# A change to a kernel

A Trainium2 kernel in raw Bass. Each change is traced through the code before it is run; then its result is given, and at the end why.

## The inputs

From the reference program:

~~~python
kernel_name = 'mk_conv_preact_d4_conv_nchw1024_r2_3c9fa2'
~~~

The reference program's inputs, by name, type and shape:

~~~text
x: float32 [8, 512, 32, 32]
L0_conv_conv_w: float32 [512, 537]
L0_conv_conv_b: float32 [512]
L1_conv_in_proj_w: float32 [1536, 512]
L1_conv_in_proj_b: float32 [1536]
L1_conv_dw_w: float32 [512, 1, 3]
L1_conv_dw_b: float32 [512]
L1_conv_dbc_w: float32 [34, 512]
L1_conv_dbc_b: float32 [34]
L1_conv_A_log: float32 [2, 8]
L1_conv_Dparam: float32 [2]
L1_conv_mobius: float32 [2, 4]
L1_conv_out_proj_w: float32 [512, 512]
L1_conv_out_proj_b: float32 [512]
L2_conv_weight: float32 [512, 512]
L2_conv_bias: float32 [512, 1]
L3_conv_weight: float32 [512, 512]
L3_conv_bias: float32 [512, 1]
~~~

## The kernel

This version passes the check below. Parts that the changes do not touch are left out, as marked.

~~~python
from contextlib import ExitStack
import numpy as np
import concourse.bass as bass
from concourse import mybir
F32, F16, I32 = mybir.dt.float32, mybir.dt.float16, mybir.dt.int32
ALU, ACT, AX = mybir.AluOpType, mybir.ActivationFunctionType, mybir.AxisListType
P = 128
B, C, H, W = 8, 512, 32, 32
N = H * W
KC = C // P
HALF = 512
NT = N // P
S, HEADS = 8, 2
DH = C // HEADS
J = 1 + 2 * S
ROW = DH + J
G = 16
T8 = 8
TAPS = 25
# ... lines 20 to 69 left out
    return at, np.concatenate(cols, axis=1)
def build(nc, d):
    at, packed = constants()
    with ExitStack() as ctx:
        def sb(name, shape, dt=F32):
            return ctx.enter_context(nc.sbuf_tensor(name, shape, dt))
        def sem(name):
            return ctx.enter_context(nc.semaphore(name))
        w_hi = {"L0": sb("w0_hi", [P, KC, C], F16), "in": sb("win_hi", [P, KC, 3 * C], F16),
                "L2": sb("w2_hi", [P, KC, C], F16), "L3": sb("w3_hi", [P, KC, C], F16)}
        w_lo = {"L0": sb("w0_lo", [P, KC, C], F16), "in": sb("win_lo", [P, KC, 3 * C], F16),
                "L2": sb("w2_lo", [P, KC, C], F16), "L3": sb("w3_lo", [P, KC, C], F16)}
# ... lines 82 to 85 left out
        def const(name):
            o, n = at[name]
            return cst[:, o:o + n]
        ident, upto, after, same8, after8 = map(const, ("ident", "upto", "after", "same8", "after8"))
# ... lines 90 to 92 left out
        odd = sb("odd", [P, KC * N])
        gate = sb("gate", [P, KC, N])
        res = sb("res", [P, KC, N])
        rows = sb("rows", [P, HEADS * NT * ROW])
        work = sb("work", [P, 2 * N])
        work2 = sb("work2", [P, 7 * DH])
# ... lines 99 to 109 left out
        minus_half = sb("minus_half", [P, 1])[:, :]
        par = sb("par", [P, 64])
        corr = sb("corr", [P, 2 * HALF], F16)
        rank = sb("rank", [P, HEADS, NT], I32)
        deq8 = sb("deq8", [P, HEADS, T8])
        amat = sb("amat", [P, HEADS, S])
        gdiag = sb("gdiag", [P, 2, NT])
# ... lines 117 to 120 left out
        odd_hi, odd_lo = pair(odd)
        conv_in = even[:, 0:KC * (N + 2)].rearrange("p (b n) -> p b n", b=KC)
        conv_out = res[:, 2:4, :]
        yscan = even[:, 0:KC * N].rearrange("p (h c d) -> p h c d", h=HEADS, c=NT)
        rows4 = rows[:, :].rearrange("p (h t r) -> p h t r", h=HEADS, t=NT)
        ytok = [rows[:, h * NT * ROW:h * NT * ROW + NT * DH].rearrange("p (t d) -> p t d", t=NT)
                for h in range(HEADS)]
        gram = rows[:, 0:NT * PITCH].rearrange("p (t w) -> p t w", t=NT)
        rnorm = rows[:, NT * PITCH:NT * PITCH + N + 2 * 64]
        rdiag = rows[:, NT * PITCH + N + 128:NT * PITCH + 2 * N + 128].rearrange("p (t k) -> p t k", t=NT)
        corr_tok = gate[:, 0, 0:NT * TAPS].rearrange("p (t k) -> p t k", t=NT)
        corr3 = gate[:, 1, 0:NT * 96].rearrange("p (t a k) -> p t a k", t=NT, a=3)
        xn = x_next[:, :, :].rearrange("p k n -> p (k n)")
        pfac, qfac, pT, qT = (xn[:, a * N:(a + 1) * N] for a in range(4))
        mmat = work[:, 0:N]
        diag = work[:, N:2 * N]
        normed = work[:, :].rearrange("p (b n) -> p b n", b=4)
        tmp = work2[:, 0:3 * HALF].rearrange("p (b n) -> p b n", b=3)
        hst = work2[:, :].rearrange("p (c d) -> p c d", c=7)
        bdbc_sb = sb("bdbc_sb", [P, HEADS * J])
        ps = [ctx.enter_context(nc.psum_tensor(f"bank{i}", [P, HALF], F32)) for i in range(8)]
# ... lines 142 to 150 left out
        d_scan = [nc.dram_tensor(f"d_scan{h}", (N, ROW), F32, kind="Internal").ap() for h in range(HEADS)]
        d_score = nc.dram_tensor("d_score", (P, HEADS * NT), F32, kind="Internal").ap()
        d_y = [nc.dram_tensor(f"d_y{h}", (N, DH), F32, kind="Internal").ap() for h in range(HEADS)]
        B0, BIN, BCONV, BOUT, BL2, BL3, TAP, WMAX, SCL, INV = 0, 4, 16, 20, 24, 28, 32, 44, 48, 52
# ... lines 155 to 163 stand in the diff
            yt_mm y_gate y_res silu2 half_in""".split()
# ... lines 165 to 171 stand in the diff
                   sp_dve=10, sp_act=2, row_ready=1, scattered0=16 * NT, scattered1=16 * NT, scanrows0=16, scanrows1=16,
                   fac_mv=8, fac_mm=2 * HEADS, fac_arg=3 * HEADS, fac_exp=3 * HEADS, fac_gam=HEADS, fac_pq=2 * HEADS,
# ... lines 174 to 179 stand in the diff
            if n or name in primed:
                eng.wait_ge(s[name], i * per[name] + n + primed.get(name, 0))
        def added(u):
            stg, v = divmod(u, 8)
            if stg == 3:
                return "res_pool", 12 + v + 1
            return ("res_pool", 4 * stg + v + 1) if v < 4 else ("res_dve", 4 * stg + v - 3)
        def add(eng, i, u, src, base):
# ... lines 188 to 192 left out
            eng.tensor_tensor(x[:, o, c], src[:, o, c], tmp[:, u % 3, :], ALU.add).then_inc(s[added(u)[0]], 1)
# ... lines 194 to 197 left out
            return (part,) + divmod(u, KC)
        block = ctx.enter_context(nc.Block())
        wsrc = {"L0": (d["w0t"], C), "in": (d["wint"], 3 * C), "L2": (d["w2t"], C), "L3": (d["w3t"], C)}
        flat = lambda t: t[:, :, :].rearrange("p k n -> p (k n)")
        stage = {"L0": flat(x)[:, 0:KC * C], "L2": flat(res)[:, KC * C:2 * KC * C], "L3": odd[:, 0:KC * C]}
        in_stage = [flat(gate)[:, 0:3 * C], flat(gate)[:, 3 * C:6 * C], flat(res)[:, 0:3 * C], rows[:, 0:3 * C]]
        wchunks = {}
        for name in ("L0", "L2", "L3"):
            wchunks[name] = [(k, stage[name][:, k * C:(k + 1) * C]) for k in range(KC)]
        wchunks["in"] = [(k, in_stage[k]) for k in range(KC)]
        corr_stage = flat(x)[:, KC * C:KC * C + C]
        score_row = odd[:, KC * C:KC * C + HEADS * N]
        cmp_row = rows[:, 2 * N:3 * N].rearrange("p (n t) -> p n t", t=NT)
# ... lines 211 to 217 stand in the diff
            def weights(name):
                src, n = wsrc[name]
                for k, v in wchunks[name]:
                    eng.dma_start(v, src[k * P:(k + 1) * P, :]).then_inc(s["w_in_" + name], 16)
            weights("L0")
# ... lines 223 to 231 stand in the diff
            eng.dma_start(w_out[:, :, :], d["woutt"].rearrange("(k p) o -> p k o", p=P)).then_inc(s["par_in"], 16)
            def image(i, last):
                wait(eng, "gram_ev", i, NT)
                wait(eng, "gram_pad", i, 5)
                eng.dma_start(d_gram.rearrange("t p w -> p t w"), gram).then_inc(s["gram_out"], 16)
                wait(eng, "gram_out", i, 16)
                for t in range(NT):
                    band = bass.AP(d_gram.tensor, d_gram.offset + t * P * PITCH, [[PITCH + 1, P], [W, 5], [1, 5]])
                    eng.dma_start(corr_tok[:, t, :].rearrange("p (r c) -> p r c", r=5), band).then_inc(s["gram_in"], 16)
                for h in range(HEADS):
                    wait(eng, f"scattered{h}", i, 16 * NT)
                    eng.dma_start(rows4[:, h], d_scan[h].rearrange("(c p) r -> p c r", p=P)).then_inc(s[f"scanrows{h}"], 16)
                for h in range(HEADS):
                    wait(eng, "y_ev", i, 4 * (h + 1))
                    eng.dma_start(d_y[h].rearrange("(c p) r -> p c r", p=P), yscan[:, h]).then_inc(s[f"y_out{h}"], 16)
                if not last:
                    wait(eng, "y_mm", i, 4 * HEADS)
                    for k in range(KC):
                        eng.dma_start(x_next[:, k, :], d["x"][bass.ds(i + 1, 1), k * P:(k + 1) * P, :].rearrange("a p n -> (a p) n")).then_inc(s["x_in"], 16)
# ... lines 251 to 257 stand in the diff
        @block.gpsimd
        def _(eng):
# ... lines 260 to 268 stand in the diff
                for k in range(KC):
                    wait(eng, "gn_var", i, 4 * g + k + 1)
                    eng.tensor_tensor(stat[:, k, 4:5], stat[:, k, 3:4], minus_half, ALU.pow).then_inc(s["gn_rstd"], 1)
            def low_part(i, n):
                wait(eng, "gn_hi", i, n + 1)
                wait(eng, "gn_norm", i, n + 1)
                c = slice(HALF, 2 * HALF)
                eng.tensor_tensor(even_lo[:, n % 4, c], normed[:, n % 4, :], even_hi[:, n % 4, c],
                                  ALU.subtract).then_inc(s["gn_split2"], 1)
# ... lines 278 to 290 stand in the diff
                wait(eng, "gemm_done", i, 8)
                eng.nop(nofuse=True)
                eng.memset(conv_in[:, :, 0:N + 2:N + 1], 0.0).then_inc(s["conv_pad"], 1)
                wait(eng, "row_ready", i, 1)
# ... lines 295 to 300 stand in the diff
                def diagonal(h):
                    wait(eng, "fac_8", i, 5 * h + 5)
                    wait(eng, "m_ev", i, 2 * h)
                    eng.tensor_tensor(diag.rearrange("p (c b t) -> p c b t", c=NT, t=T8),
                                      md8[:, :].rearrange("p (c t) -> p c t", c=NT).unsqueeze(2).broadcast_to([P, NT, 16, T8]),
                                      const("block16").unsqueeze(1).unsqueeze(3).broadcast_to([P, NT, 16, T8]),
                                      ALU.mult).then_inc(s["fac_diag"], 1)
                def gather(h):
# ... lines 309 to 311 left out
                    for t in range(NT):
                        eng.indirect_dma_start(ytok[h][:, t, :], None, d_y[h],
                                               bass.IndirectOffsetOnAxis(ap=rank[:, h, t:t + 1], axis=0)).then_inc(s[f"y_in{h}"], 16)
# ... lines 315 to 321 left out
                for u in range(16, 20):
                    add(eng, i, u, x, 40)
                rstd(i, 3)
                for u in range(24, 32):
                    if u == 28 and not last:
                        rstd(i + 1, 0)
# ... lines 328 to 334 stand in the diff
        def _(eng):
            act = eng.activation
            eng.dma_start(cst[:, :], d["cst"]).then_inc(s["cst_in"], 16)
            eng.dma_start(mob[:, 0:8], d["mob"].broadcast_to([P, 8])).then_inc(s["mob_in"], 16)
            for name, col, n in (("b0", B0, 4), ("bin", BIN, 12), ("bconv", BCONV, 4), ("bout", BOUT, 4),
                                 ("bl2", BL2, 4), ("bl3", BL3, 4)):
# ... lines 341 to 352 stand in the diff
            act(mob[:, 20:22], mob[:, 18:20], ACT.Sqrt).then_inc(s["p_sqrt"], 1)
            eng.wait_ge(s["p_score"], SCORES)
            eng.dma_start(d_score, score_col).then_inc(s["score_out"], 16)
            eng.wait_ge(s["score_out"], 16)
            eng.dma_start(score_row, d_score.rearrange("p q -> (p q)").unsqueeze(0).broadcast_to([P, HEADS * N])).then_inc(s["score_in"], 16)
            scale = lambda name: par[:, SCL + WI[name]:SCL + WI[name] + 1]
            eng.wait_ge(s["w_scl"], 4)
            for k, v in wchunks["L0"]:
# ... lines 361 to 374 stand in the diff
                c = slice(half * HALF, (half + 1) * HALF)
# ... lines 376 to 384 left out
                act(dst[:, k, c], src[:, k, c], ACT.Identity, bias=stat[:, k, 5:6], scale=stat[:, k, 4:5]).then_inc(s["gn_hi"], 1)
            def evac_res(i, u, base, bias, inv, func):
                half, o = divmod(u % 8, KC)
                wait(eng, "gemm_done", i, base + u % 8 + 1)
                if u >= 3:
                    wait(eng, added(u - 3)[0], i, added(u - 3)[1])
                bank = bank_of[base + u % 8]
                act(tmp[:, u % 3, :], ps[bank][:, :], func, bias=par[:, bias + o:bias + o + 1],
                    scale=inv).then_inc(s["gemm_evac"], 1)
            def inv(name):
                return par[:, INV + WI[name]:INV + WI[name] + 1]
            def evac_unit(i, q):
# ... lines 397 to 399 left out
                if part == 0:
                    dst = conv_in[:, o, 1 + half * HALF:1 + (half + 1) * HALF]
                else:
                    dst = (gate, res)[part - 1][:, o, c]
                col = BIN + (0, 8, 4)[part] + o
                act(dst, ps[bank_of[8 + q]][:, :], ACT.Silu, bias=par[:, col:col + 1], scale=inv("in")).then_inc(s["gemm_evac"], 1)
                if part == 1:
                    wait(eng, "gemm_evac", i, 8 + q + 1)
# ... lines 408 to 413 stand in the diff
                    if u >= 5:
                        hi(i, u0 // 8 + 1, u - 5, x)
# ... lines 416 to 426 stand in the diff
                evacs(i, 0, 0, B0, inv("L0"), ACT.Relu)
# ... lines 428 to 444 left out
                act(sm[:, 4, :], sm[:, 3, :], ACT.Exp, scale=-1.0).then_inc(s["sp_act"], 1)
# ... lines 446 to 449 left out
                for h in range(HEADS):
                    wait(eng, "fac_mm", i, 2 * h + 2)
                    act(gam[32 * h:32 * h + 8, :], ps[7][32 * h:32 * h + 8, 320:328], ACT.Exp,
                        scale=par[32 * h:32 * h + 8, 60:61]).then_inc(s["fac_gam"], 1)
# ... lines 454 to 457 left out
                    for half in range(2):
                        wait(eng, "fac_tp", i, 4 * h + half + 1)
                        act(pT[:, half * HALF:(half + 1) * HALF], ps[3 + half][:, :], ACT.Copy,
                            scale=const("keep")[:, h:h + 1]).then_inc(s["fac_ptq"], 1)
                    for half in range(2):
                        wait(eng, "fac_tp", i, 4 * h + half + 3)
                        act(qT[:, half * HALF:(half + 1) * HALF], ps[5 + half][:, :], ACT.Copy).then_inc(s["fac_ptq"], 1)
                    filler(1 + h)
                    for j in range(4):
                        wait(eng, "y_mm", i, 4 * h + j + 1)
                        act(yscan[:, h, 2 * j:2 * j + 2, :], ps[3 + j % 2][:, :].rearrange("p (c d) -> p c d", c=2),
                            ACT.Copy).then_inc(s["y_ev"], 1)
# ... lines 470 to 483 left out
            def tok_evac(i, k):
                wait(eng, "tok_mm", i, k + 1)
                for half in range(2):
# ... lines 487 to 493 stand in the diff
        def _(eng):
# ... lines 495 to 501 stand in the diff
            eng.wait_ge(s["p_abcd"], 2)
            c = 1
            TT(mob[:, 16:18], mob[:, 16:18], mob[:, 18:20], ALU.subtract).then_inc(s["p_score"], 1)
            eng.wait_ge(s["p_score"], 1)
            STT(mob[:, 18:20], mob[:, 16:18], -1.0, mob[:, 16:18], ALU.mult, ALU.max).then_inc(s["p_score"], 1)
            eng.wait_ge(s["p_score"], 2)
            TS(mob[:, 18:20], mob[:, 18:20], 0.001, None, ALU.max).then_inc(s["p_abcd"], 1)
            eng.wait_ge(s["p_sqrt"], 1)
            eng.reciprocal(mob[:, 22:24], mob[:, 20:22]).then_inc(s["p_score"], 1)
            c = 3
            eng.wait_ge(s["p_score"], c)
            for h in range(HEADS):
                TS(mob[:, 8 + 4 * h:12 + 4 * h], mob[:, 4 * h:4 * h + 4], mob[:, 22 + h:23 + h], None, ALU.mult).then_inc(s["p_score"], 1)
                c += 1
            eng.wait_ge(s["p_score"], c)
# ... lines 517 to 543 left out
            def maxima(name, views, col):
                eng.wait_ge(s["w_in_" + name], 16 * len(views) if name != "L0" else 16 * (KC + 3))
                for n, v in enumerate(views):
                    ins = eng.tensor_reduce(wmax[:, col + n:col + n + 1], v, AX.X, ALU.max, apply_absolute_value=True)
                    ins.then_inc(s["w_max"], 1)
            def scales(first, n, rnd):
                eng.wait_ge(s["w_maxt"], rnd + 1)
                eng.tensor_reduce(par[0:n, 62:63], ps[7][0:n, 0:P], AX.X, ALU.max).then_inc(s["w_maxr"], 1)
                eng.wait_ge(s["w_maxr"], 2 * rnd + 1)
                TS(par[0:n, WMAX:WMAX + n], ident[0:n, 0:n], par[0:n, 62:63], None, ALU.mult).then_inc(s["w_maxr"], 1)
                eng.wait_ge(s["w_maxb"], rnd + 1)
                scl = par[:, SCL + first:SCL + first + n].bitcast(I32)
                invs = par[:, INV + first:INV + first + n].bitcast(I32)
                eng.tensor_copy(par[:, SCL + first:SCL + first + n], ps[7][:, 0:n]).then_inc(s["w_scl"], 1)
                eng.wait_ge(s["w_scl"], 4 * rnd + 1)
                TS(scl, scl, 0x7F800000, None, ALU.bitwise_and).then_inc(s["w_scl"], 1)
                eng.wait_ge(s["w_scl"], 4 * rnd + 2)
                TS(invs, scl, float(14 << 23), float(-(13 << 23)), ALU.max, ALU.add).then_inc(s["w_scl"], 1)
                eng.wait_ge(s["w_scl"], 4 * rnd + 3)
                TS(scl, invs, -1.0, float(254 << 23), ALU.mult, ALU.add).then_inc(s["w_scl"], 1)
                eng.wait_ge(s["w_scl"], 4 * rnd + 4)
            def low(name, k, v):
                return STT(w_lo[name][:, k, :], v, par[:, SCL + WI[name]:SCL + WI[name] + 1], w_hi[name][:, k, :],
                           ALU.mult, ALU.subtract)
            maxima("L0", [v for _, v in wchunks["L0"]] + [corr_stage], 0)
# ... lines 569 to 586 stand in the diff
                b, _, raw, _ = stats_of(g)
                if g == 0:
                    eng.wait_ge(s["x_in"], (i + 1) * per["x_in"])
                else:
                    name, n = added(8 * (g - 1) + 4 * half + k)
                    wait(eng, name, i, n)
                eng.bn_stats(b[:, k, half, :], src[:, k, half * HALF:(half + 1) * HALF]).then_inc(s[raw], 1)
            def gn_a(i, g, k, src):
# ... lines 595 to 601 left out
                STT(st[:, k, 1:2], st[:, k, 0:1], st[:, k, 0:1], st[:, k, 1:2],
                    ALU.mult, ALU.add).then_inc(s["gn_stat"], 1)
            def gn_b(i, g, k):
                q = 4 * g + k
                _, st, _, _ = stats_of(g)
# ... lines 607 to 609 left out
                STT(st[:, k, 2:3], st[:, k, 0:1], st[:, k, 0:1], st[:, k, 1:2],
                    ALU.mult, ALU.subtract).then_inc(s["gn_neg"], 1)
                wait(eng, "gn_neg", i, q + 1)
                TS(st[:, k, 3:4], st[:, k, 2:3], -1.0, EPS, ALU.mult, ALU.add).then_inc(s["gn_var"], 1)
            def gn_c(i, g, n, src):
                half, k = divmod(n, KC)
                _, st, _, _ = stats_of(g)
# ... lines 617 to 660 left out
            def first_norm(i):
# ... lines 662 to 672 left out
                for n in range(4, 8):
# ... lines 674 to 729 stand in the diff
                wait(eng, "gram_row", i, 2)
                for t in range(NT):
# ... lines 732 to 737 stand in the diff
                   ALU.mult).then_inc(s["corr_msk"], 1)
                for half in range(2):
# ... lines 740 to 745 stand in the diff
                    wait(eng, "conv_pad", i, 1)
# ... lines 747 to 749 left out
                    w = [par[:, TAP + 3 * k + j:TAP + 3 * k + j + 1] for j in range(3)]
                    TS(dst, src[:, 1:N + 1], w[1], par[:, BCONV + k:BCONV + k + 1], ALU.mult, ALU.add).then_inc(s["conv_mac"], 1)
                    wait(eng, "conv_mac", i, 3 * k + 1)
                    STT(dst, src[:, 0:N], w[0], dst, ALU.mult, ALU.add).then_inc(s["conv_mac"], 1)
                    wait(eng, "conv_mac", i, 3 * k + 2)
                    STT(dst, src[:, 2:N + 2], w[2], dst, ALU.mult, ALU.add).then_inc(s["conv_mac"], 1)
# ... lines 756 to 766 left out
                TS(v(5), v(4), 1.0, None, ALU.add).then_inc(s["sp_dve"], 1)
                wait(eng, "sp_dve", i, 2)
                TS(v(7), v(5), -1.0, None, ALU.add).then_inc(s["sp_dve"], 1)
                wait(eng, "sp_dve", i, 3)
                TS(v(3), v(7), 0.0, None, ALU.is_equal).then_inc(s["sp_dve"], 1)
                wait(eng, "sp_dve", i, 4)
                wait(eng, "sp_act", i, 2)
                TT(v(7), v(7), v(3), ALU.add).then_inc(s["sp_dve"], 1)
                TT(v(6), v(6), v(3), ALU.add).then_inc(s["sp_dve"], 1)
                wait(eng, "sp_dve", i, 6)
                eng.reciprocal(v(5), v(7)).then_inc(s["sp_dve"], 1)
# ... lines 778 to 781 left out
                STT(z, z, 0.0, v(6), ALU.max, ALU.add).then_inc(s["sp_dve"], 1)
                wait(eng, "sp_dve", i, 10)
                for h in range(HEADS):
# ... lines 785 to 790 stand in the diff
                    wait(eng, "yt_mm", i, k + 1)
                    wait(eng, "silu2", i, 8)
                    wait(eng, "gemm_evac", i, 32)
                    for half in range(2):
                        c = slice(half * HALF, (half + 1) * HALF)
                        TT(gate[:, k, c], ps[yt_banks[k][half]][:, :], gate[:, k, c], ALU.mult).then_inc(s["y_gate"], 1)
                        wait(eng, "y_gate", i, 2 * k + half + 1)
                        TT(gate[:, k, c], gate[:, k, c], res[:, k, c], ALU.add).then_inc(s["y_res"], 1)
# ... lines 799 to 804 left out
            def scan_vec(i, h):
# ... lines 806 to 812 left out
                TT(mv[:, 0], dtg, left.unsqueeze(1).broadcast_to([P, NT, G]), ALU.mult).then_inc(s["fac_mv"], 1)
                TT(mv[:, 1], dtg, right.unsqueeze(1).broadcast_to([P, NT, G]), ALU.mult).then_inc(s["fac_mv"], 1)
# ... lines 815 to 830 left out
                TT(q4, q4, cst_c.unsqueeze(2).broadcast_to([P, NT, G, S]), ALU.mult).then_inc(s["fac_pq"], 1)
# ... lines 832 to 835 left out
                TT(a8, a8, wgt.unsqueeze(2).broadcast_to([P, NT, T8, S]), ALU.mult).then_inc(s["fac_8"], 1)
                wait(eng, "fac_8", i, 5 * h + 2)
                wait(eng, "fac_diag", i, h)
                eng.tensor_reduce(md8[:, :], arg8[:, :, :], AX.X, ALU.add).then_inc(s["fac_8"], 1)
                wait(eng, "fac_8", i, 5 * h + 3)
                m8 = md8[:, :].rearrange("p (c t) -> p c t", c=NT)
                TT(m8, m8, const("within8").unsqueeze(1).broadcast_to([P, NT, T8]), ALU.mult).then_inc(s["fac_8"], 1)
                wait(eng, "fac_8", i, 5 * h + 4)
                TT(m8, m8, deq8[:, h, :].unsqueeze(1).broadcast_to([P, NT, T8]), ALU.add).then_inc(s["fac_8"], 1)
                hp = slice(32 * h, 32 * h + 8)
                for c in range(NT - 1):
# ... lines 847 to 850 left out
                    else:
                        wait(eng, "h_st", i, 7 * h + c)
                        STT(hst[hp, c, :], hst[hp, c - 1, :], gam[hp, c:c + 1], inc, ALU.mult, ALU.add).then_inc(s["h_st"], 1)
                wait(eng, "fac_diag", i, h + 1)
                for half in range(2):
# ... lines 856 to 862 stand in the diff
        def _(eng):
# ... lines 864 to 875 stand in the diff
                    wait(eng, "gn_got", i, 4 * g + k)
                if g == 2 and k == 0:
                    wait(eng, "gemm_evac", i, 36)
                mm(gn_ps, const("group_mean"), (st if g else st_next)[:, k, 0:2], True, True).then_inc(s["gn_sum"], 1)
            def passes(wname, his, los, o, half, k, bank, start, stop):
                c = slice(half * HALF, (half + 1) * HALF)
# ... lines 882 to 898 left out
                            gn_sum(i, g, 3)
# ... lines 900 to 905 stand in the diff
                    a, z = (64 if t == 0 else 0), (WIN - 64 if t == NT - 1 else WIN)
                    tok, win = slice(t * P, (t + 1) * P), slice(t * P - 64 + a, t * P - 64 + z)
                    for k in range(KC):
# ... lines 909 to 914 stand in the diff
                    for k in chunks:
                        passes("L0", even_hi, even_lo, o, half, k, bank_of[u], k == 0, False)
                def corr_part(u):
                    half, o = divmod(u, KC)
                    mm(ps[bank_of[u]][:, :], w_corr[0:96, o * P:(o + 1) * P], corr[0:96, half * HALF:(half + 1) * HALF],
# ... lines 920 to 922 left out
                wait(eng, "gram_rd", i, 1)
                for half in range(2):
                    wait(eng, "gram_row", i, half)
                    mm(ps[7][:, :], const("ones"), rdiag[:, 4 * half:4 * half + 4, :].rearrange("p t k -> p (t k)"),
                       True, True).then_inc(s["gram_rb"], 1)
                main(2)
                wait(eng, "gram_ev", i, NT)
                for u in (3, 4, 5, 6):
                    main(u)
                wait(eng, "corr_msk", i, 1)
                wait(eng, "gram_pad", i, 5)
                wait(eng, "gram_row", i, 2)
                for half in range(2):
                    wait(eng, "corr_lo", i, half)
# ... lines 937 to 1087 left out
                eng.wait_ge(s["w_lo_rest"], 2 * KC)
                stage_gemm(2, 40, lambda n: wait(eng, "gn_split", i, split_n(2, n)), lambda u, k: split_part(2, u, k))
# ... lines 1090 to 1096 stand in the diff
def kernel(**inputs):
    import concourse.bacc as bacc
    from concourse.bass_utils import run_bass_kernel_spmd as run
    g = {k: np.asarray(v) for k, v in inputs.items()}
    _, packed = constants()
    cols = lambda b: b.reshape(-1, P).T
    conv_w = g["L0_conv_conv_w"]
    alog = g["L1_conv_A_log"]
# ... lines 1105 to 1130 left out
~~~

## The check

Each version is built for the chip and then run in the instruction-level simulator with its race detector on. The run must end, and the outputs must be finite and agree with the reference within bounds. A version can fail by a data race, a semaphore race, a deadlock, NaN or inf, wrong values, a read of memory that it has not written, or a refusal by the build. The simulator fills memory that was never written with NaN and refuses most reads of bytes that still belong to an earlier tile.

## Change 1, to the kernel above

~~~diff
--- before.py
+++ after.py
@@ -155,9 +155,9 @@
         WI = {"L0": 0, "in": 1, "L2": 2, "L3": 3}
         names = """w_in_L0 w_in_in w_in_L2 w_in_L3 w_hi_L0 w_hi_in w_hi_L2 w_hi_L3 w_lo_L0 w_lo_in w_lo_rest
             w_sc_in w_max w_maxc w_maxt w_maxr w_maxb w_scl w_corrz mob_in par_in cst_in score_out score_in
-            p_abcd p_sqrt p_count a_neg p_score p_rank a_in a_exp
+            p_abcd p_sqrt p_count p_zero a_neg p_score p_rank a_in a_exp
             x_in x_out gn_raw gn_raw0 gn_stat gn_sum gn_got gn_var gn_neg gn_rstd gn_bias gn_hi gn_norm gn_split gn_split2
-            gram_mm gram_d gram_sqrt gram_r gram_rd gram_rb gram_row gram_ev gram_pad gram_out gram_in corr_msk corr_t corr_cp corr_lo
+            gram_mm gram_d gram_pow gram_r gram_rd gram_rb gram_row gram_ev gram_pad gram_out gram_in corr_msk corr_t corr_cp corr_lo
             gemm_done gemm_evac res_pool res_dve
             conv_pad conv_mac conv_act tok_mm tok_ev dbc_mm sp_z sp_dve sp_act row_ready scattered0 scattered1 scanrows0 scanrows1
             fac_mv fac_mm fac_arg fac_exp fac_gam fac_pq fac_8 fac_diag fac_tp fac_ptq mm_m m_ev dh_mm h_st y_mm y_ev y_out0 y_out1 y_in0 y_in1
@@ -165,7 +165,7 @@
         s = {n: sem(n) for n in names}
         per = dict(x_in=16 * KC, x_out=16 * KC, gn_raw=36, gn_raw0=12, gn_stat=16, gn_sum=16, gn_got=16, gn_var=16, gn_neg=16, gn_rstd=16,
                    gn_bias=16, gn_hi=32, gn_norm=32, gn_split=28, gn_split2=4,
-                   gram_mm=NT, gram_d=NT, gram_sqrt=1, gram_r=2, gram_rd=1, gram_rb=2, gram_row=2, gram_ev=NT,
+                   gram_mm=NT, gram_d=NT, gram_pow=1, gram_r=1, gram_rd=1, gram_rb=2, gram_row=2, gram_ev=NT,
                    gram_pad=5, gram_out=16, gram_in=16 * NT, corr_msk=1, corr_t=2, corr_cp=2, corr_lo=2,
                    gemm_done=56, gemm_evac=56, res_pool=20, res_dve=12,
                    conv_pad=1, conv_mac=3 * KC, conv_act=KC, tok_mm=KC, tok_ev=KC, dbc_mm=1, sp_z=2,
@@ -174,6 +174,7 @@
                    fac_8=5 * HEADS, fac_diag=HEADS, fac_tp=4 * HEADS, fac_ptq=4 * HEADS, mm_m=2 * HEADS,
                    m_ev=2 * HEADS, dh_mm=4 * HEADS, h_st=7 * HEADS, y_mm=4 * HEADS, y_ev=4 * HEADS,
                    y_out0=16, y_out1=16, y_in0=16 * NT, y_in1=16 * NT, yt_mm=KC, y_gate=2 * KC, y_res=2 * KC, silu2=8)
+        CMP_STEPS = 3 * NT + 2 * NT - 2 + 1
         SCORES = 5 + 2 * 14
         primed = {"x_out": 16}
         def wait(eng, name, i, n):
@@ -211,7 +212,8 @@
         cmp_tile = rows[:, 3 * N:3 * N + 2 * P].rearrange("p (b n) -> p b n", b=2)
         score_col = md8[:, 0:HEADS * NT]
         counts = sm[:, 0:3, :]
-        mob = sb("mob", [P, 24])
+        mob = sb("mob", [P, 40])
+        rank_sum = sb("rank_sum", [P, HEADS * NT])
         wmax = sb("wmax", [P, 17])
         @block.sync
         def _(eng):
@@ -223,9 +225,9 @@
             eng.wait_ge(s["w_corrz"], 1)
             for r in range(3):
                 eng.dma_start(corr_stage[32 * r:32 * r + TAPS, :], d["wct"]).then_inc(s["w_in_L0"], 16)
-            weights("in")
             for k in range(KC):
                 eng.dma_start(x_next[:, k, :], d["x"][0, k * P:(k + 1) * P, :]).then_inc(s["x_in"], 16)
+            weights("in")
             weights("L2")
             weights("L3")
             eng.dma_start(w_dbc[:, :, :], d["wdbct"].rearrange("(k p) o -> p k o", p=P)).then_inc(s["par_in"], 16)
@@ -251,7 +253,8 @@
                 for k in range(KC):
                     wait(eng, added(28 + k)[0], i, added(28 + k)[1])
                     eng.dma_start(d["out"][bass.ds(i, 1), k * P:(k + 1) * P, :].rearrange("a p n -> (a p) n"), x[:, k, :]).then_inc(s["x_out"], 16)
-            with eng.Fori(0, B - 1) as i:
+            image(0, False)
+            with eng.Fori(1, B - 1) as i:
                 image(i, False)
             image(B - 1, True)
             eng.wait_ge(s["x_out"], B * per["x_out"] + primed["x_out"])
@@ -260,9 +263,6 @@
             eng.sem_inc(s["x_out"], primed["x_out"])
             eng.memset(corr_stage, 0.0).then_inc(s["w_corrz"], 1)
             eng.memset(minus_half, -0.5).then_inc(s["half_in"], 1)
-            for n, (k, v) in enumerate(wchunks["in"]):
-                eng.wait_ge(s["w_hi_in"], n + 1)
-                eng.tensor_tensor(w_lo["in"][:, k, :], v, w_hi["in"][:, k, :], ALU.subtract).then_inc(s["w_lo_in"], 1)
             eng.wait_ge(s["half_in"], 1)
             def rstd(i, g):
                 stat = st if g else st_next
@@ -278,13 +278,19 @@
             rstd(0, 0)
             for n in range(4, 8):
                 low_part(0, n)
-            eng.wait_ge(s["p_rank"], 1)
             def image(i, last):
+                first = isinstance(i, int) and i == 0
                 eng.memset(gram[:, :, 0:2], 0.0).then_inc(s["gram_pad"], 1)
                 eng.memset(gram[:, :, 2 + WIN:PITCH], 0.0).then_inc(s["gram_pad"], 1)
                 eng.memset(gram[:, 0, 2:2 + 64], 0.0).then_inc(s["gram_pad"], 1)
                 eng.memset(gram[:, NT - 1, 2 + WIN - 64:2 + WIN], 0.0).then_inc(s["gram_pad"], 1)
                 eng.memset(corr3[:, :, :, TAPS:], 0.0).then_inc(s["gram_pad"], 1)
+                wait(eng, "gram_r", i, 1)
+                eng.tensor_tensor(gdiag[:, 0, :], gdiag[:, 1, :], minus_half.broadcast_to([P, NT]), ALU.pow).then_inc(s["gram_pow"], 1)
+                if first:
+                    for n, (k, v) in enumerate(wchunks["in"]):
+                        eng.wait_ge(s["w_hi_in"], n + 1)
+                        eng.tensor_tensor(w_lo["in"][:, k, :], v, w_hi["in"][:, k, :], ALU.subtract).then_inc(s["w_lo_in"], 1)
                 for u in range(4):
                     add(eng, i, u, x_next, 0)
                 rstd(i, 1)
@@ -295,6 +301,9 @@
                 wait(eng, "tok_ev", i, KC)
                 eng.nop(nofuse=True)
                 for h in range(HEADS):
+                    if first:
+                        eng.wait_ge(s["p_rank"], h + 1)
+                        eng.nop(nofuse=True)
                     for t in range(NT):
                         eng.indirect_dma_start(d_scan[h], bass.IndirectOffsetOnAxis(ap=rank[:, h, t:t + 1], axis=0),
                                                rows4[:, h, t, :], None).then_inc(s[f"scattered{h}"], 16)
@@ -328,7 +337,8 @@
                     add(eng, i, u, x, 48)
                     if u >= 28 and not last:
                         low_part(i + 1, u - 24)
-            with eng.Fori(0, B - 1) as i:
+            image(0, False)
+            with eng.Fori(1, B - 1) as i:
                 image(i, False)
             image(B - 1, True)
         @block.scalar
@@ -341,12 +351,12 @@
                 eng.dma_start(par[:, col:col + n], d[name]).then_inc(s["par_in"], 16)
             eng.dma_start(par[:, TAP:TAP + 3 * KC], d["taps"]).then_inc(s["par_in"], 16)
             eng.dma_start(bdbc_sb[:, :], d["bdbc"].broadcast_to([P, HEADS * J])).then_inc(s["par_in"], 16)
-            eng.dma_start(mob[:, 8:24], d["alog"].broadcast_to([P, 16])).then_inc(s["a_in"], 16)
+            eng.dma_start(mob[:, 24:40], d["alog"].broadcast_to([P, 16])).then_inc(s["a_in"], 16)
             eng.dma_start(par[:, 56:58], d["dpar"].broadcast_to([P, 2])).then_inc(s["a_in"], 16)
             for h in range(HEADS):
                 eng.dma_start(par[32 * h:32 * h + 8, 58:59], d["alog_col"][h]).then_inc(s["a_in"], 16)
             eng.wait_ge(s["a_in"], 64)
-            act(amat[:, :, :].rearrange("p h s -> p (h s)"), mob[:, 8:24], ACT.Exp).then_inc(s["a_exp"], 1)
+            act(amat[:, :, :].rearrange("p h s -> p (h s)"), mob[:, 24:40], ACT.Exp).then_inc(s["a_exp"], 1)
             for h in range(HEADS):
                 act(par[32 * h:32 * h + 8, 59:60], par[32 * h:32 * h + 8, 58:59], ACT.Exp).then_inc(s["a_exp"], 1)
             eng.wait_ge(s["p_abcd"], 3)
@@ -361,14 +371,6 @@
                 act(w_hi["L0"][:, k, :], v, ACT.Copy, scale=scale("L0")).then_inc(s["w_hi_L0"], 1)
             for r in range(3):
                 act(w_corr[32 * r:32 * r + 32, :], corr_stage[32 * r:32 * r + 32, :], ACT.Copy, scale=par[32 * r:32 * r + 32, SCL:SCL + 1]).then_inc(s["w_hi_L0"], 1)
-            eng.wait_ge(s["w_scl"], 8)
-            for n, (k, v) in enumerate(wchunks["in"]):
-                act(v, v, ACT.Copy, scale=scale("in")).then_inc(s["w_sc_in"], 1)
-                eng.wait_ge(s["w_sc_in"], n + 1)
-                act(w_hi["in"][:, k, :], v, ACT.Copy).then_inc(s["w_hi_in"], 1)
-            for name in ("L2", "L3"):
-                for k, v in wchunks[name]:
-                    act(w_hi[name][:, k, :], v, ACT.Copy, scale=scale(name)).then_inc(s["w_hi_" + name], 1)
             eng.wait_ge(s["par_in"], 16 * 10)
             def hi(i, g, n, src):
                 half, k = divmod(n, KC)
@@ -408,6 +410,15 @@
                     act(dst, dst, ACT.Silu).then_inc(s["silu2"], 1)
             for n in range(2 * KC):
                 hi(0, 0, n, x_next)
+            def late_weights():
+                eng.wait_ge(s["w_scl"], 8)
+                for n, (k, v) in enumerate(wchunks["in"]):
+                    act(v, v, ACT.Copy, scale=scale("in")).then_inc(s["w_sc_in"], 1)
+                    eng.wait_ge(s["w_sc_in"], n + 1)
+                    act(w_hi["in"][:, k, :], v, ACT.Copy).then_inc(s["w_hi_in"], 1)
+                for name in ("L2", "L3"):
+                    for k, v in wchunks[name]:
+                        act(w_hi[name][:, k, :], v, ACT.Copy, scale=scale(name)).then_inc(s["w_hi_" + name], 1)
             def evacs(i, u0, base, bias, scale, func):
                 for u in range(8):
                     evac_res(i, u0 + u, base, bias, scale, func)
@@ -416,11 +427,12 @@
                 for n in range(3, 8):
                     hi(i, u0 // 8 + 1, n, x)
             def image(i, last):
-                wait(eng, "gram_d", i, NT)
-                act(gdiag[:, 1, :], gdiag[:, 0, :], ACT.Sqrt).then_inc(s["gram_sqrt"], 1)
+                first = isinstance(i, int) and i == 0
                 for half in range(2):
                     wait(eng, "gram_rb", i, half + 1)
                     act(rnorm[:, 64 + half * HALF:64 + (half + 1) * HALF], ps[7][:, :], ACT.Copy).then_inc(s["gram_row"], 1)
+                if first:
+                    late_weights()
                 for half in range(2):
                     wait(eng, "corr_t", i, half + 1)
                     act(corr[0:96, half * HALF:(half + 1) * HALF], ps[7][0:96, :], ACT.Copy).then_inc(s["corr_cp"], 1)
@@ -487,7 +499,8 @@
                     ins = act(rows4[:, k // 2, 4 * half:4 * half + 4, (k % 2) * P:(k % 2) * P + P],
                               ps[tok_banks[k % 2][half]][:, :].rearrange("p (t c) -> p t c", t=4), ACT.Copy)
                 ins.then_inc(s["tok_ev"], 1)
-            with eng.Fori(0, B - 1) as i:
+            image(0, False)
+            with eng.Fori(1, B - 1) as i:
                 image(i, False)
             image(B - 1, True)
         @block.vector
@@ -495,7 +508,6 @@
             TT, TS, STT = eng.tensor_tensor, eng.tensor_scalar, eng.scalar_tensor_tensor
             eng.wait_ge(s["mob_in"], 16)
             eng.wait_ge(s["cst_in"], 16)
-            eng.wait_ge(s["a_exp"], 3)
             m = mob[:, 0:8].rearrange("p (h c) -> p h c", h=HEADS)
             TT(mob[:, 16:18], m[:, :, 0], m[:, :, 3], ALU.mult).then_inc(s["p_abcd"], 1)
             TT(mob[:, 18:20], m[:, :, 1], m[:, :, 2], ALU.mult).then_inc(s["p_abcd"], 1)
@@ -569,18 +581,12 @@
             eng.wait_ge(s["w_max"], 5)
             eng.tensor_reduce(par[:, 44:45], wmax[:, 0:5], AX.X, ALU.max).then_inc(s["w_maxc"], 1)
             scales(0, 1, 0)
-            maxima("in", [v for _, v in wchunks["in"]], 5)
             for n, (k, v) in enumerate(wchunks["L0"]):
                 eng.wait_ge(s["w_hi_L0"], n + 1)
                 low("L0", k, v).then_inc(s["w_lo_L0"], 1)
             eng.wait_ge(s["w_hi_L0"], KC + 3)
             STT(w_corr[64:96, :], corr_stage[64:96, :], par[64:96, SCL:SCL + 1], w_corr[64:96, :],
                 ALU.mult, ALU.subtract).then_inc(s["w_lo_L0"], 1)
-            maxima("L2", [v for _, v in wchunks["L2"]], 9)
-            maxima("L3", [v for _, v in wchunks["L3"]], 13)
-            eng.wait_ge(s["w_max"], 17)
-            eng.tensor_reduce(par[:, 44:47], wmax[:, 5:17].rearrange("p (w k) -> p w k", k=KC), AX.X, ALU.max).then_inc(s["w_maxc"], 1)
-            scales(1, 3, 1)
             def stats_of(g):
                 return (bn, st, "gn_raw", 12 * (g - 1)) if g else (bn_next, st_next, "gn_raw0", 0)
             def gn_stats(i, g, k, half, src):
@@ -674,56 +680,67 @@
                     gn_c(i, 0, n, x_next)
             first_stats(0)
             first_norm(0)
-            for name in ("L2", "L3"):
-                for n, (k, v) in enumerate(wchunks[name]):
-                    eng.wait_ge(s["w_hi_" + name], n + 1)
-                    low(name, k, v).then_inc(s["w_lo_rest"], 1)
-            TS(amat[:, :, :], amat[:, :, :], -1.0, None, ALU.mult).then_inc(s["a_neg"], 1)
-            TS(par[0:8, 60:61], par[0:8, 59:60], -1.0, None, ALU.mult).then_inc(s["a_neg"], 1)
-            TS(par[32:40, 60:61], par[32:40, 59:60], -1.0, None, ALU.mult).then_inc(s["a_neg"], 1)
-            for h in range(HEADS):
-                TS(deq8[:, h, :], const("eq8"), par[:, 56 + h:57 + h], None, ALU.mult).then_inc(s["a_neg"], 1)
-            eng.memset(counts, 0.0).then_inc(s["p_count"], 1)
-            eng.wait_ge(s["p_count"], 1)
-            eng.wait_ge(s["score_in"], 16)
-            row_scores = score_row.rearrange("p (n q) -> p n q", q=HEADS * NT)
-            c = 1
-            for h in range(HEADS):
+            def late_scales():
+                maxima("in", [v for _, v in wchunks["in"]], 5)
+                maxima("L2", [v for _, v in wchunks["L2"]], 9)
+                maxima("L3", [v for _, v in wchunks["L3"]], 13)
+                eng.wait_ge(s["w_max"], 17)
+                eng.tensor_reduce(par[:, 44:47], wmax[:, 5:17].rearrange("p (w k) -> p w k", k=KC), AX.X, ALU.max).then_inc(s["w_maxc"], 1)
+                scales(1, 3, 1)
+            def late_lows():
+                for name in ("L2", "L3"):
+                    for n, (k, v) in enumerate(wchunks[name]):
+                        eng.wait_ge(s["w_hi_" + name], n + 1)
+                        low(name, k, v).then_inc(s["w_lo_rest"], 1)
+                TS(amat[:, :, :], amat[:, :, :], -1.0, None, ALU.mult).then_inc(s["a_neg"], 1)
+                TS(par[0:8, 60:61], par[0:8, 59:60], -1.0, None, ALU.mult).then_inc(s["a_neg"], 1)
+                TS(par[32:40, 60:61], par[32:40, 59:60], -1.0, None, ALU.mult).then_inc(s["a_neg"], 1)
+                for h in range(HEADS):
+                    TS(deq8[:, h, :], const("eq8"), par[:, 56 + h:57 + h], None, ALU.mult).then_inc(s["a_neg"], 1)
+            def count_ranks(h):
+                c = CMP_STEPS * h
+                if h == 0:
+                    eng.memset(counts, 0.0).then_inc(s["p_zero"], 1)
+                    eng.wait_ge(s["p_zero"], 1)
+                    eng.wait_ge(s["score_in"], 16)
+                row_scores = score_row.rearrange("p (n q) -> p n q", q=HEADS * NT)
                 for t in range(NT):
                     q = NT * h + t
                     own = score_col[:, q:q + 1]
                     tile = row_scores[:, :, q]
-                    if c > 1:
+                    if c:
                         eng.wait_ge(s["p_count"], c)
                     STT(cmp_tile[:, 0, :], tile, own, after, ALU.is_equal, ALU.mult).then_inc(s["p_count"], 1)
-                    for a, (first, n, op) in enumerate(((NT * h, t, ALU.is_le), (q + 1, NT - 1 - t, ALU.is_lt))):
+                    c += 1
+                    for a, (start, n, op) in enumerate(((NT * h, t, ALU.is_le), (q + 1, NT - 1 - t, ALU.is_lt))):
                         if n > 0:
-                            others = row_scores[:, :, first:first + n]
-                            TS(cmp_row[:, :, first % NT:first % NT + n], others, own, 0.0, op, ALU.add,
+                            others = row_scores[:, :, start:start + n]
+                            TS(cmp_row[:, :, start % NT:start % NT + n], others, own, 0.0, op, ALU.add,
                                counts[:, a, q:q + 1]).then_inc(s["p_count"], 1)
                             c += 1
-                    c += 1
                     eng.wait_ge(s["p_count"], c)
                     STT(cmp_tile[:, 1, :], tile, own, cmp_tile[:, 0, :], ALU.is_lt, ALU.add).then_inc(s["p_count"], 1)
                     c += 1
                     eng.wait_ge(s["p_count"], c)
                     eng.tensor_reduce(counts[:, 2, q:q + 1], cmp_tile[:, 1, :], AX.X, ALU.add).then_inc(s["p_count"], 1)
                     c += 1
-            eng.wait_ge(s["p_count"], c)
-            eng.tensor_reduce(score_col, counts.rearrange("p a q -> p q a"), AX.X, ALU.add).then_inc(s["p_count"], 1)
-            eng.wait_ge(s["p_count"], c + 1)
-            eng.tensor_copy(rank[:, :, :].rearrange("p h t -> p (h t)"), score_col).then_inc(s["p_rank"], 1)
-            eng.wait_ge(s["p_rank"], 1)
+                eng.wait_ge(s["p_count"], c)
+                own = rank_sum[:, NT * h:NT * h + NT]
+                eng.tensor_reduce(own, counts[:, :, NT * h:NT * h + NT].rearrange("p a q -> p q a"), AX.X, ALU.add).then_inc(s["p_count"], 1)
+                assert c + 1 == CMP_STEPS * (h + 1)
+                eng.wait_ge(s["p_count"], c + 1)
+                eng.tensor_copy(rank[:, h, :], own).then_inc(s["p_rank"], 1)
             def image(i, last):
+                first = isinstance(i, int) and i == 0
+                if first:
+                    late_scales()
                 for t in range(NT):
                     wait(eng, "gram_mm", i, (t | 1) + 1)
                     eng.tensor_tensor_reduce(work[:, t * P:(t + 1) * P], gram_ps(t)[:, 64:64 + P], ident, 1.0, 0.0,
                                              ALU.mult, ALU.add, gdiag[:, 0, t:t + 1]).then_inc(s["gram_d"], 1)
-                wait(eng, "gram_sqrt", i, 1)
-                TS(gdiag[:, 1, :], gdiag[:, 1, :], 1e-12, None, ALU.max).then_inc(s["gram_r"], 1)
-                wait(eng, "gram_r", i, 1)
-                eng.reciprocal(gdiag[:, 0, :], gdiag[:, 1, :]).then_inc(s["gram_r"], 1)
-                wait(eng, "gram_r", i, 2)
+                wait(eng, "gram_d", i, NT)
+                TS(gdiag[:, 1, :], gdiag[:, 0, :], 1e-24, None, ALU.max).then_inc(s["gram_r"], 1)
+                wait(eng, "gram_pow", i, 1)
                 wait(eng, "yt_mm", i, 0)
                 TT(rdiag, ident.unsqueeze(1).broadcast_to([P, NT, P]),
                    gdiag[:, 0, :].unsqueeze(2).broadcast_to([P, NT, P]), ALU.mult).then_inc(s["gram_rd"], 1)
@@ -732,6 +749,8 @@
                     a, z = (64 if t == 0 else 0), (WIN - 64 if t == NT - 1 else WIN)
                     STT(gram[:, t, 2 + a:2 + z], gram_ps(t)[:, a:z], gdiag[:, 0, t:t + 1],
                         rnorm[:, t * P + a:t * P + z], ALU.mult, ALU.mult).then_inc(s["gram_ev"], 1)
+                if first:
+                    late_lows()
                 wait(eng, "gram_in", i, 16 * NT)
                 TT(corr3[:, :, :, 0:TAPS], corr_tok.unsqueeze(2).broadcast_to([P, NT, 3, TAPS]),
                    const("inside").rearrange("p (t k) -> p t k", t=NT).unsqueeze(2).broadcast_to([P, NT, 3, TAPS]),
@@ -740,6 +759,8 @@
                     wait(eng, "corr_cp", i, half + 1)
                     c = slice(half * HALF, (half + 1) * HALF)
                     TT(corr[32:64, c], ps[7][32:64, :], corr[32:64, c], ALU.subtract).then_inc(s["corr_lo"], 1)
+                if first:
+                    count_ranks(0)
                 adds_norm(i, 0, x_next, 0)
                 for k in range(KC):
                     wait(eng, "gemm_evac", i, 8 + 4 + k + 1)
@@ -785,6 +806,8 @@
                     ins = TT(rows4[:, h, :, DH + 1:DH + 1 + S], rows4[:, h, :, DH + 1:DH + 1 + S],
                              rows4[:, h, :, DH].unsqueeze(2).broadcast_to([P, NT, S]), ALU.mult)
                 ins.then_inc(s["row_ready"], 1)
+                if first:
+                    count_ranks(1)
                 for h in range(HEADS):
                     scan_vec(i, h)
                 for k in range(KC):
@@ -856,7 +879,8 @@
                     wait(eng, "mm_m", i, 2 * h + half + 1)
                     c = slice(half * HALF, (half + 1) * HALF)
                     TT(mmat[:, c], ps[3 + half][:, :], diag[:, c], ALU.add).then_inc(s["m_ev"], 1)
-            with eng.Fori(0, B - 1) as i:
+            image(0, False)
+            with eng.Fori(1, B - 1) as i:
                 image(i, False)
             image(B - 1, True)
         @block.tensor
@@ -864,12 +888,13 @@
             def mm(out, lhsT, rhs, start, stop, **kw):
                 return eng.matmul(out, lhsT, rhs, start=start, stop=stop, skip_group_check=True, **kw)
             eng.wait_ge(s["cst_in"], 16)
-            for rnd, n in enumerate((1, 3)):
+            def exchange(rnd, n):
                 eng.wait_ge(s["w_maxc"], rnd + 1)
                 eng.transpose(ps[7][0:n, 0:P], par[:, WMAX:WMAX + n], ident).then_inc(s["w_maxt"], 1)
                 eng.wait_ge(s["w_maxr"], 2 * rnd + 2)
                 mm(ps[7][:, 0:n], const("ones")[0:n, :], par[0:n, WMAX:WMAX + n], True, True).then_inc(s["w_maxb"], 1)
-            eng.wait_ge(s["w_scl"], 5)
+            exchange(0, 1)
+            eng.wait_ge(s["w_scl"], 1)
             def gn_sum(i, g, k):
                 wait(eng, "gn_stat", i, 4 * g + k + 1)
                 if g or k:
@@ -900,6 +925,7 @@
             for k in range(KC):
                 gn_sum(0, 0, k)
             def image(i, last):
+                first = isinstance(i, int) and i == 0
                 wait(eng, "gn_split", i, 4)
                 wait(eng, "gn_split2", i, 4)
                 for t in range(NT):
@@ -909,6 +935,8 @@
                         for n, (l, r) in enumerate(((even_hi, even_hi), (even_hi, even_lo), (even_lo, even_hi))):
                             ins = mm(gram_ps(t)[:, a:z], l[:, k, tok], r[:, k, win], k == 0 and n == 0, k == KC - 1 and n == 2)
                     ins.then_inc(s["gram_mm"], 1)
+                if first:
+                    exchange(1, 3)
                 eng.wait_ge(s["w_lo_L0"], KC + 1)
                 def main(u, chunks=range(KC)):
                     half, o = divmod(u, KC)
@@ -1090,7 +1118,8 @@
                 stage_gemm(3, 48, lambda n: wait(eng, "gn_split", i, split_n(3, n)), lambda u, k: split_part(3, u, k))
                 if not last:
                     wait(eng, "gemm_evac", i, 56)
-            with eng.Fori(0, B - 1) as i:
+            image(0, False)
+            with eng.Fori(1, B - 1) as i:
                 image(i, False)
             image(B - 1, True)
     return nc
~~~

### Trace

1. Diff, in order.
- Names: adds `p_zero`, replaces `gram_sqrt` by `gram_pow`, and cuts `gram_r` to 1 per image. `CMP_STEPS` is new.
- `mob` grows to 40 columns; `rank_sum` is added.
- Sync: the `x_next` loads move ahead of `weights("in")`. Every engine's loop becomes image 0, `Fori(1, B-1)`, last image.
- GpSimd: the `w_lo["in"]` block moves into image 0, after the `gram_pad` memsets and a new `pow`. The `p_rank` wait moves to the scatter.
- Scalar: `alog` goes to `mob[:, 24:40]`. `late_weights` runs in image 0 after `gram_row`. The Sqrt goes.
- Vector: `late_scales`, `late_lows`, `count_ranks(0)` and `count_ranks(1)` move into image 0, and the `a_exp` wait goes.
- Tensor: `exchange(1, 3)` moves after the gram matmuls, and the start-up wait falls from `w_scl` 5 to 1.

2. `CMP_STEPS`. Per head there are NT first STTs, NT second STTs and NT reductions, which is 24. The TS counts give two per t except one at t=0 and one at t=7, so 2*8-2 = 14. The final reduce adds 1. The sum is 39 = 24+16-2+1. The increments in the loop match c, and head 1 starts at c=39. The assert holds.

3. Gram diagonal. Vector waits `gram_d` NT and writes `gdiag[:, 1, :]` as max(diag, 1e-24). GpSimd waits `gram_r` 1, raises it to -0.5 into `gdiag[:, 0, :]` and increments `gram_pow`. Vector waits for 1 before `rdiag`. All of it is SBUF. The exponent `minus_half` is written under `half_in`, and `eng.wait_ge(s["half_in"], 1)` stays. max(sqrt(d),1e-12) and sqrt(max(d,1e-24)) are equal, so the value is kept.

4. `mob`. The alog columns now are 24:40 and the score scratch runs over 8:24, so the removed `a_exp` wait no longer guards an overlap there. Does `late_lows` read `amat` unordered? It first waits `w_hi_L3`, which Scalar increments after its own wait on `a_in` and its Exp instructions. No direct completion wait on `a_exp` remains in the printed lines, but Scalar's queue is strict FIFO and many instructions stand between. Minor beside what follows.

5. Exchange 1 and bank 7. Tensor waits `w_maxc` 2, transposes into `ps[7]`, waits `w_maxr` 4 and multiplies. Vector reads it in `scales(1, 3, 1)`. The next printed write to `ps[7]` is `gram_rb`, after `gram_rd` 1, which Vector issues after `scales` had waited on its `w_scl` 8. That closes for bank 7. The banks of the unprinted `main` calls before it are left out.

6. Does image 0 form a cycle? Vector's `late_scales` needs the sync loads and `exchange(1,3)`; Tensor gets there after `gram_mm`, which needs `gn_split` and `gn_split2` from the prologue. Vector then needs `gram_pow`, which GpSimd gives before its `w_hi_in` wait. Tensor gives `gram_rb`, Scalar copies and runs `late_weights`, and `w_scl` 8 is already there. Vector's `late_lows` and GpSimd's `w_lo_in` follow. `count_ranks(0)` gives `p_rank` 1, `count_ranks(1)` gives 2 after `row_ready`. No cycle appears in these lines.

7. Which bytes do the postponed `in` weights occupy? The stages are `in_stage = [flat(gate)[:, 0:3 * C], flat(gate)[:, 3 * C:6 * C], flat(res)[:, 0:3 * C], rows[:, 0:3 * C]]`, so chunk 3 sits in `rows[:, 0:1536]`, chunk 0 in gate 0:1536. `gram = rows[:, 0:NT * PITCH]` starts at the same column 0.

8. GpSimd now opens image 0 with `eng.memset(gram[:, :, 0:2], 0.0)`. Trip t=0 writes `rows[:, 0:2]`, inside chunk 3; the third memset writes `rows[:, 2:66]`. The fifth, into `corr3`, writes in `gate[:, 1, 0:768]`, flat columns from 1024 on, inside chunks 0 (1024:1536) and possibly chunk 1.

9. Does a wait order these memsets with the load of the stage? Before, GpSimd waited `w_hi_in` 1 to 4 and read every chunk in the subtraction first, then `p_rank`. Both waits are gone ahead of the memsets. What is left is `half_in`, `gn_var` and `gn_hi`/`gn_norm` in `rstd(0, 0)` and `low_part`, which rest on `x_in`, `gn_hi` also on Scalar's `par_in` wait. The `x_in` DMAs are now issued before `weights("in")`, and `w_in_in` is waited on only in `maxima("in", ...)` inside Vector's image 0. Nothing puts Vector's read of `rows[:, 0:1536]` before the memset. Vector's max reduction and GpSimd's write to `rows[:, 0:2]` are unordered. The suspicion stands.

10. More of the same. Vector's `gram[:, t, ...]` STTs (`gram_ev`) write chunk 3 while Scalar's `late_weights` scales it in place; no `w_hi_in` wait lies before them. Sync's `gram_in` DMA writes `corr_tok` in `gate[:, 0, 0:200]`, chunk 0, waiting only on `gram_ev`, `gram_pad` and `gram_out`.

11. `count_ranks(1)` writes `cmp_row = rows[:, 2N:3N]`, columns 2048:3072. `rows4` has ROW = 256+17 = 273, and head 1 starts at 8*273 = 2184. After `row_ready` those are live scan rows: head 1's are overwritten before their scatter, and head 0's tile 7 (1911:2184) may be in the scatter released by `p_rank` 1. A second race, and wrong rows besides.

12. Weighing. No build refusal or cycle is seen. Steps 8 and 9 come first in time and need no special schedule, since no wait connects the accesses. The overwritten weights and rows would give wrong values, but the race detector should report the unordered writes first. The forecast is a data race on `rows` or `gate` between GpSimd's opening memsets and the staged `in` weights.

Verdict before the run: it fails with a data race (chance of passing: 3 in 100).

### Result

The version failed with a data race.

~~~text
RaceCondition: Single-core race (core 0)
WRITE(rows) without proper synchronization with prior op READ(rows) which is DVE instruction #101, but this WRITE is only synchronized with DVE instructions through #97.
Prior Instruction I-2391 : DVE TensorReduce out=[dt.float32@wmax_set+8:[[17, 128], [1, 1]]] in=[dt.float32@rows_set:[[4368, 128], [1, 1536]]] op=AluOpType.max axis=AxisListType.X apply_absolute_value=True  update:S[w_max]++1
Current Instruction I-268 :  PL Memset out=[dt.float32@rows_set:[[4368, 128], [260, 8], [1, 2]]] mode=Const constant=0  update:S[gram_pad]++1
~~~

## Trying a fix

Steps 8 and 9 found it: Pool memset I-268 writes `rows` unordered after DVE reduction #101 (I-2391), Pool being synchronized only through #97. Steps 10 and 11 name the siblings. Disjoint staging keeps the late preparation; both rank counts must precede reuse of `odd` and `rows`.

~~~diff
--- before.py
+++ after.py
@@ -129,6 +129,6 @@
         rnorm = rows[:, NT * PITCH:NT * PITCH + N + 2 * 64]
         rdiag = rows[:, NT * PITCH + N + 128:NT * PITCH + 2 * N + 128].rearrange("p (t k) -> p t k", t=NT)
-        corr_tok = gate[:, 0, 0:NT * TAPS].rearrange("p (t k) -> p t k", t=NT)
-        corr3 = gate[:, 1, 0:NT * 96].rearrange("p (t a k) -> p t a k", t=NT, a=3)
+        corr_tok = gate[:, 3, 0:NT * TAPS].rearrange("p (t k) -> p t k", t=NT)
+        corr3 = gate[:, 3, NT * TAPS:NT * (TAPS + 96)].rearrange("p (t a k) -> p t a k", t=NT, a=3)
         xn = x_next[:, :, :].rearrange("p k n -> p (k n)")
         pfac, qfac, pT, qT = (xn[:, a * N:(a + 1) * N] for a in range(4))
@@ -202,5 +202,6 @@
         flat = lambda t: t[:, :, :].rearrange("p k n -> p (k n)")
         stage = {"L0": flat(x)[:, 0:KC * C], "L2": flat(res)[:, KC * C:2 * KC * C], "L3": odd[:, 0:KC * C]}
-        in_stage = [flat(gate)[:, 0:3 * C], flat(gate)[:, 3 * C:6 * C], flat(res)[:, 0:3 * C], rows[:, 0:3 * C]]
+        in_stage = [flat(gate)[:, 0:3 * C], flat(gate)[:, 3 * C:6 * C], flat(res)[:, 0:3 * C],
+                    flat(x)[:, (KC + 1) * C:(KC + 4) * C]]
         wchunks = {}
         for name in ("L0", "L2", "L3"):
@@ -292,4 +293,5 @@
                         eng.wait_ge(s["w_hi_in"], n + 1)
                         eng.tensor_tensor(w_lo["in"][:, k, :], v, w_hi["in"][:, k, :], ALU.subtract).then_inc(s["w_lo_in"], 1)
+                    eng.wait_ge(s["w_lo_in"], KC)
                 for u in range(4):
                     add(eng, i, u, x_next, 0)
@@ -689,4 +691,5 @@
                 scales(1, 3, 1)
             def late_lows():
+                eng.wait_ge(s["a_exp"], 3)
                 for name in ("L2", "L3"):
                     for n, (k, v) in enumerate(wchunks[name]):
@@ -762,4 +765,6 @@
                 if first:
                     count_ranks(0)
+                    count_ranks(1)
+                    eng.wait_ge(s["w_lo_in"], KC)
                 adds_norm(i, 0, x_next, 0)
                 for k in range(KC):
@@ -807,6 +812,4 @@
                              rows4[:, h, :, DH].unsqueeze(2).broadcast_to([P, NT, S]), ALU.mult)
                 ins.then_inc(s["row_ready"], 1)
-                if first:
-                    count_ranks(1)
                 for h in range(HEADS):
                     scan_vec(i, h)
~~~

Chunk 3 fills `x` columns 2560:4096; the correction views end at gate column 4040, above chunks 0 and 1. The `w_lo_in` waits protect `x` before its adds, and the `a_exp` wait orders `late_lows` directly. Both counts now run after `gram_in` and before normalization overwrites `odd`. No SBUF is added and no cycle is visible. Unprinted aliases of `gate` or `x`, or an unprinted early use, remain the main risk; a pass is more likely than not. Chance of passing: 66 in 100.

The patched version passed the check.

The pass confirms that the patched version shows no race or wrong value in the simulator; it was not run on a chip. The restaging cures the reported fault. Head 1's count gives up its later place after `row_ready`. Pool's own `w_lo_in` wait and the `a_exp` wait were not tested alone. "both rank counts must precede reuse" is too strong: separate buffers for head 1's scores and comparisons would also serve.

## Why change 1 failed

The rule comes from the code and the message: a write to staged bytes must be ordered after their load and after every earlier access to them, and across engines that takes a wait or a chain of waits. Before change 1, GpSimd waited `w_hi_in` 1 to 4, subtracted, and waited `p_rank` 1 before its first memset of `gram`. Scalar raised `w_hi_in` only after `w_scl` 8, which came after Vector's reductions of the `in` chunks. Change 1 moved these waits behind the `gram` memsets, so nothing ordered Vector's reduction of chunk 3 in `rows` before them.

A chip could compute wrong values. The Trainium skill's architecture page calls unsynced concurrent access to the same memory a real hazard. Zeros could enter the weights (not run).

The trace in hindsight. The forecast before the first run was right; steps 7 to 9 decided it.

Step 8's "possibly chunk 1" can be firmed up: the failing version's `corr3` spans flat gate columns 1024:1792, so 1536:1792 lies in chunk 1. The first run stopped before the faults of steps 10 and 11. The patched version removes those faults: `corr_tok` and `corr3` move to gate columns 3072:4040, chunk 3 leaves `rows`, and head 1 is counted before the scan rows are written.

Step 11 leaves out a likely further fault: `count_ranks(1)` also read `score_row` in `odd` after `adds_norm`, whose stage likely overwrites it through `odd_lo`. That rests on left-out lines.

The pass shows that the patched version has no deadlock in the simulator. It does not prove step 6 for the failing version, because the patch also moves `count_ranks(1)`. It does not settle step 4's doubt for the failing version, because the patch put a direct `a_exp` wait into `late_lows`.

To carry over. When start-up work is postponed into the first iteration, list every staging and scratch buffer that it still loads, reads or writes. Then check, on every engine, that each access of that iteration to aliased bytes is ordered against the postponed accesses wherever either of the two writes, and that neither overwrites values the other still needs.
